# Start-up reordering: per-weight load semaphores, a staged high/low weight split, and a new arena layout for the staging buffers

A Trainium2 kernel in raw Bass, reviewed for correctness before it was run.

## The reference

~~~python
import numpy as np
import jax
import jax.numpy as jnp
def _softmax(x, axis=-1):
    return jax.nn.softmax(x, axis=axis)
def _gelu(x):
    return jax.nn.gelu(x, approximate=True)
def _silu(x):
    return jax.nn.silu(x)
def _sigmoid(x):
    return jax.nn.sigmoid(x)
def _layernorm(x, axis=-1, eps=1e-05):
    m = jnp.mean(x, axis=axis, keepdims=True)
    v = jnp.var(x, axis=axis, keepdims=True)
    return (x - m) / jnp.sqrt(v + eps)
def _scatter_add(tgt, idx, src, axis=0):
    return tgt.at[idx].add(src)
def _segment_sum(src, seg, n):
    return jax.ops.segment_sum(src, seg, n)
kernel_name = 'mk_adj_preln_d2_adj_r2_48e021'
def setup_inputs(seed: int=0):
    np.random.seed(seed)
    _w = jnp.asarray
    def _rec_inputs():
        import jax
        import jax.numpy as jnp
        _gk = jax.random.key(seed)
        x = -0.0001538 + 1 * jax.random.normal(jax.random.fold_in(_gk, 1), (16, 512, 384), jnp.float32)
        _a = jax.random.bernoulli(jax.random.fold_in(_gk, 2), 0.015625, (16, 512, 512))
        _a = jnp.logical_or(_a, jnp.swapaxes(_a, -1, -2))
        _a = jnp.logical_or(_a, jnp.eye(512, dtype=bool))
        adj = _a
        return (x, adj)
    x, adj = _rec_inputs()
    def _L0_gnn_setup():
        import jax, jax.numpy as jnp
        import numpy as np
        B, S, H = (4, 1024, 384)
        NUM_HEADS = 6
        HEAD_SIZE = H // NUM_HEADS
        NEG = -9000000000000000.0
        def _heads(x):
            b, s, _ = x.shape
            return x.reshape(b, s, NUM_HEADS, HEAD_SIZE).transpose(0, 2, 1, 3)
        key = jax.random.key(seed)
        ks = jax.random.split(key, 10)
        seq_inputs = jax.random.normal(ks[0], (B, S, H), dtype=jnp.float32)
        gm = jax.random.randint(ks[1], (B, S, S), 0, 2) > 0
        graph_mask = gm | jnp.eye(S, dtype=bool)[None]
        sc = 1.0 / np.sqrt(H)
        Wq = jax.random.normal(ks[2], (H, H), dtype=jnp.float32) * sc
        bq = jnp.zeros((H,), dtype=jnp.float32)
        Wk = jax.random.normal(ks[3], (H, H), dtype=jnp.float32) * sc
        bk = jnp.zeros((H,), dtype=jnp.float32)
        Wv = jax.random.normal(ks[4], (H, H), dtype=jnp.float32) * sc
        bv = jnp.zeros((H,), dtype=jnp.float32)
        Wf = jax.random.normal(ks[5], (H, H), dtype=jnp.float32) * sc
        bf = jnp.zeros((H,), dtype=jnp.float32)
        return {'seq_inputs': seq_inputs, 'Wq': Wq, 'bq': bq, 'Wk': Wk, 'bk': bk, 'Wv': Wv, 'bv': bv, 'Wf': Wf, 'bf': bf, 'graph_mask': graph_mask}
    _L0_gnn_all = _L0_gnn_setup()
    _L0_gnn_in = {k: v for k, v in _L0_gnn_all.items() if k in ('Wq', 'bq', 'Wk', 'bk', 'Wv', 'bv', 'Wf', 'bf')}
    del _L0_gnn_all
    def _L1_gnn_setup():
        import jax, jax.numpy as jnp
        import numpy as np
        ATT_HEAD = 12
        IN_DIM = 384
        OUT_DIM = IN_DIM // ATT_HEAD
        LEAKY_ALPHA = 0.2
        B, N = (8, 256)
        key = jax.random.key(seed)
        ks = jax.random.split(key, 8)
        feat_in = jax.random.normal(ks[0], (B, N, IN_DIM), dtype=jnp.float32)
        adj = jax.random.randint(ks[1], (B, N, N), 0, 2) > 0
        lim_W = float(np.sqrt(6.0 / (IN_DIM + OUT_DIM)))
        W = jax.random.uniform(ks[2], (ATT_HEAD, IN_DIM, OUT_DIM), minval=-lim_W, maxval=lim_W, dtype=jnp.float32)
        b = jnp.zeros((OUT_DIM,), dtype=jnp.float32)
        lim_w = float(np.sqrt(6.0 / (OUT_DIM + 1)))
        w_src = jax.random.uniform(ks[3], (ATT_HEAD, OUT_DIM, 1), minval=-lim_w, maxval=lim_w, dtype=jnp.float32)
        w_dst = jax.random.uniform(ks[4], (ATT_HEAD, OUT_DIM, 1), minval=-lim_w, maxval=lim_w, dtype=jnp.float32)
        std_H = float(np.sqrt(2.0 / (IN_DIM + IN_DIM)))
        H_w = jax.random.normal(ks[5], (IN_DIM, IN_DIM), dtype=jnp.float32) * std_H
        H_b = jax.random.normal(ks[6], (IN_DIM,), dtype=jnp.float32) * 0.01
        return {'feat_in': feat_in, 'adj': adj, 'W': W, 'b': b, 'w_src': w_src, 'w_dst': w_dst, 'H_w': H_w, 'H_b': H_b}
    _L1_gnn_all = _L1_gnn_setup()
    _L1_gnn_in = {k: v for k, v in _L1_gnn_all.items() if k in ('W', 'b', 'w_src', 'w_dst', 'H_w', 'H_b')}
    del _L1_gnn_all
    return {'x': x, 'adj': adj, 'L0_gnn_Wq': _L0_gnn_in['Wq'], 'L0_gnn_bq': _L0_gnn_in['bq'], 'L0_gnn_Wk': _L0_gnn_in['Wk'], 'L0_gnn_bk': _L0_gnn_in['bk'], 'L0_gnn_Wv': _L0_gnn_in['Wv'], 'L0_gnn_bv': _L0_gnn_in['bv'], 'L0_gnn_Wf': _L0_gnn_in['Wf'], 'L0_gnn_bf': _L0_gnn_in['bf'], 'L1_gnn_W': _L1_gnn_in['W'], 'L1_gnn_b': _L1_gnn_in['b'], 'L1_gnn_w_src': _L1_gnn_in['w_src'], 'L1_gnn_w_dst': _L1_gnn_in['w_dst'], 'L1_gnn_H_w': _L1_gnn_in['H_w'], 'L1_gnn_H_b': _L1_gnn_in['H_b']}
def reference(x, adj, L0_gnn_Wq, L0_gnn_bq, L0_gnn_Wk, L0_gnn_bk, L0_gnn_Wv, L0_gnn_bv, L0_gnn_Wf, L0_gnn_bf, L1_gnn_W, L1_gnn_b, L1_gnn_w_src, L1_gnn_w_dst, L1_gnn_H_w, L1_gnn_H_b):
    import jax
    import jax.numpy as jnp
    def _L0_gnn_ref(seq_inputs, Wq, bq, Wk, bk, Wv, bv, Wf, bf, graph_mask):
        import jax, jax.numpy as jnp
        import numpy as np
        B, S, H = (4, 1024, 384)
        NUM_HEADS = 6
        HEAD_SIZE = H // NUM_HEADS
        NEG = -9000000000000000.0
        def _heads(x):
            b, s, _ = x.shape
            return x.reshape(b, s, NUM_HEADS, HEAD_SIZE).transpose(0, 2, 1, 3)
        q = _heads(seq_inputs @ Wq + bq)
        k = _heads(seq_inputs @ Wk + bk)
        v = _heads(seq_inputs @ Wv + bv)
        scores = jnp.einsum('bhqd,bhkd->bhqk', q, k) / np.sqrt(HEAD_SIZE)
        bias = jnp.where(graph_mask, 0.0, NEG)[:, None]
        probs = jax.nn.softmax(scores + bias, axis=-1)
        ctx = jnp.einsum('bhqk,bhkd->bhqd', probs, v)
        ctx = ctx.transpose(0, 2, 1, 3).reshape(seq_inputs.shape[0], seq_inputs.shape[1], H)
        return ctx @ Wf + bf
    def _L1_gnn_ref(feat_in, adj, W, b, w_src, w_dst, H_w, H_b):
        import jax, jax.numpy as jnp
        import numpy as np
        ATT_HEAD = 12
        IN_DIM = 384
        OUT_DIM = IN_DIM // ATT_HEAD
        LEAKY_ALPHA = 0.2
        B, N = (8, 256)
        h = jnp.einsum('bnd,ade->bane', feat_in, W)
        th = jnp.tanh(h)
        attn_src = jnp.einsum('bane,aeo->bano', th, w_src)
        attn_dst = jnp.einsum('bane,aeo->bano', th, w_dst)
        attn = attn_src + jnp.swapaxes(attn_dst, 2, 3)
        attn = jnp.where(attn >= 0, attn, LEAKY_ALPHA * attn)
        mask = ~adj[:, None, :, :]
        attn = jnp.where(mask, jnp.float32(-999.0), attn)
        attn = jax.nn.softmax(attn, axis=-1)
        feat_out = jnp.einsum('banm,bame->bane', attn, h) + b
        feat_out = jnp.swapaxes(feat_out, 1, 2).reshape(feat_in.shape[0], feat_in.shape[1], -1)
        feat_out = jax.nn.elu(feat_out)
        gate = jax.nn.sigmoid(feat_in @ H_w.T + H_b)
        return gate * feat_out + (1.0 - gate) * feat_in
    h = jnp.maximum(_layernorm(x, axis=-1), 0.0)
    x = x + _L0_gnn_ref(h, L0_gnn_Wq, L0_gnn_bq, L0_gnn_Wk, L0_gnn_bk, L0_gnn_Wv, L0_gnn_bv, L0_gnn_Wf, L0_gnn_bf, adj)
    h = jnp.maximum(_layernorm(x, axis=-1), 0.0)
    x = x + _L1_gnn_ref(h, adj, L1_gnn_W, L1_gnn_b, L1_gnn_w_src, L1_gnn_w_dst, L1_gnn_H_w, L1_gnn_H_b)
    return x
_drawn_inputs = setup_inputs
def setup_inputs(seed=0):
    import zlib
    import numpy as np
    out = dict(_drawn_inputs(seed))
    spreads = {'L0_gnn_bq': (0.0, 0.8),
     'L0_gnn_bk': (0.0, 2.0),
     'L0_gnn_bv': (0.0, 0.1),
     'L0_gnn_bf': (0.0, 0.1),
     'L1_gnn_b': (0.0, 0.1)}
    factors = {'L1_gnn_w_src': 17.943, 'L1_gnn_H_b': 38.173}
    for name, (base, spread) in spreads.items():
        noise = np.random.default_rng([zlib.crc32(name.encode()), seed]).standard_normal(out[name].shape)
        drawn = base * np.exp(spread * noise) if base else spread * noise
        out[name] = jnp.asarray(drawn.astype(out[name].dtype))
    for name, factor in factors.items():
        out[name] = (out[name] * factor).astype(out[name].dtype)
    return out
~~~

## The kernel before

This version passed the check below.

Parts that the change does not touch are left out, as marked.

~~~python
from contextlib import ExitStack
import numpy as np
import concourse.bass as bass
from concourse import mybir
F32 = mybir.dt.float32
F32R = mybir.dt.float32r
BF16 = mybir.dt.bfloat16
U8 = mybir.dt.uint8
ALU = mybir.AluOpType
ACT = mybir.ActivationFunctionType
AX_X = mybir.AxisListType.X
START = 1
B, N, D = 16, 512, 384
P = 128
TT = N // P
FC = D // P
NH0, DH0 = 6, 64
NPAIR = NH0 // 2
NH1, DH1 = 12, 32
HG = P // DH1
NG = NH1 // HG
EPS = 1e-5
NEG = 9000000000000000.0
SCALE = 1.0 / DH0 ** 0.5
LEAKY = 0.2
DROW = 32
ROWS = DROW + NH1
def named(name, n):
    return [(name, i) for i in range(n)]
OPEN = named("norm1", TT) + [("q", 0), ("k", 0), ("q", 1), ("k", 1), ("v", 0)]
OWN = ([("q", 2), ("k", 2)] + named("adj", TT) + named("out", TT)
       + [("norm2", 0), ("norm2", 1), ("gate", 0), ("norm2", 2), ("norm2", 3)] + named("feat", FC)
       + named("tok", TT) + [("gate", 1), ("uq", 0), ("gate", 2), ("gate", 3)])
FIRST = OPEN + [("v", 1), ("v", 2), ("v", 3)]
TURN = OWN + OPEN + named("fin", TT) + [("v", 1), ("v", 2), ("v", 3)]
LAST = OWN + named("fin", TT)
# ... lines 37 to 48 left out
def build(nc, x, adj, wq, wk, wv, wf, w1, hw, bc, bf, hb, wsd, ident, pick_in, out):
    with ExitStack() as ctx:
        def sb(name, shape, dt=F32):
            return ctx.enter_context(nc.sbuf_tensor(name, shape, dt))
        def sem(name):
            return ctx.enter_context(nc.semaphore(name))
# ... lines 55 to 92 left out
        uqT = sb("uqT", [P, TT, ROWS])
        nqT = sb("nqT", [P, TT, NH1])
        u_den = sb("u_den", [P, TT, NG, HG, DH1])
        rden = sb("rden", [P, 2, NG, HG])
        KB = 256
        arena = sb("arena", [P, 50 * KB])
        def view(start_kb, *shape):
            n = int(np.prod(shape))
            v = arena[:, int(start_kb * KB):int(start_kb * KB) + n]
            if len(shape) == 1:
                return v
            names_ = "abc"[:len(shape)]
            return v.rearrange("p (%s) -> p %s" % (" ".join(names_), " ".join(names_)),
                               **{c: s for c, s in zip(names_, shape)})
        pT_early = [view(18, TT, N), view(0, TT, N)]
        pT_late = [view(26, TT, N), view(34, TT, N)]
        probs = [view(26, TT, N), view(34, TT, N), view(42, TT, N)]
        feat = view(26, FC, N)
        gate = view(0, TT, D)
        th = view(6, FC, N)
        numT = view(6, NG, N)
        h_tok = view(12, TT, D)
        fin_q = view(12, TT, D)
        t_ring = view(18, 2, N)
        edge = view(26, 8, N)
        denT = view(42, N)
        fin_f = view(44, 2, D)
        dd_rows = view(42, N)[0:ROWS]
        x_rows = view(44, N)[0:NH1]
        r_full = view(46, N)[0:NH1]
        stage = [view(4.5 * i, FC, D) for i in range(6)]
        pick_stage = view(30, NH1)
        def bank(name):
            return ctx.enter_context(nc.psum_tensor(name, [P, N], F32))
        work = [bank("work0"), bank("work1")]
        score = [bank("score0"), bank("score1")]
        turn = [bank("turn0"), bank("turn1")]
        acc = [bank("acc0"), bank("acc1")]
        rbank = score + turn
        consts_in = sem("consts_in")
        split_hi = sem("split_hi")
        setup_done = sem("setup_done")
        pool_setup = sem("pool_setup")
        x_loaded = sem("x_loaded")
        adj_loaded = sem("adj_loaded")
        res_loaded = sem("res_loaded")
        out_stored = sem("out_stored")
        stat_ready = sem("stat_ready")
        mean_ready = sem("mean_ready")
        var_ready = sem("var_ready")
        rstd_ready = sem("rstd_ready")
        shift_ready = sem("shift_ready")
        xn_ready = sem("xn_ready")
        hn_ready = sem("hn_ready")
        xb_ready = sem("xb_ready")
        mask_ready = sem("mask_ready")
        work_full = sem("work_full")
        work_drained = [sem("work_drained0"), sem("work_drained1")]
        hi_ready = sem("hi_ready")
        qk_high = sem("qk_high")
# ... lines 153 to 171 left out
        rlo_ready = sem("rlo_ready")
        r_spread = sem("r_spread")
        hu_ready = sem("hu_ready")
        relu_ready = sem("relu_ready")
        max_ready = sem("max_ready")
        edge_ready = sem("edge_ready")
        last_edge_ready = sem("last_edge_ready")
        agg_done = sem("agg_done")
        num_drained = sem("num_drained")
        den_drained = sem("den_drained")
        rden_ready = sem("rden_ready")
        pos_ready = sem("pos_ready")
        elu_exp = sem("elu_exp")
        diff_ready = sem("diff_ready")
        gated = sem("gated")
        out_ready = sem("out_ready")
        waits_passed = {e.engine: sem(f"waits_passed{i}")
                        for i, e in enumerate((nc.sync, nc.gpsimd, nc.vector, nc.tensor))}
        NCONST = 6 + 6
        def bank_of(g, *name):
            return work[place(g, *name)[0]]
        def mark_drained(ins, g, *name):
            ins.then_inc(work_drained[place(g, *name)[0]], 1)
        def drained(eng, g, *name):
            bank, before, _ = place(g, *name)
            eng.wait_ge(work_drained[bank], START + before + 1)
        def work_free(eng, g, *name):
            bank, before, _ = place(g, *name)
            eng.wait_ge(work_drained[bank], START + before)
        def prime(eng, *sems):
            for s in sems:
                eng.sem_inc(s, START)
        def settle(eng):
            eng.sem_inc(waits_passed[eng.engine], 1)
        def filled(eng, g, *name):
            eng.wait_ge(work_full, place(g, *name)[2] + 1)
        HI = 2 * TT + NPAIR
        STEPS = NG * TT
        block = ctx.enter_context(nc.Block())
        @block.sync
        def _(sp):
            for n, s in zip(names, stage):
                sp.dma_start(s, w_dram[n].rearrange("(c p) n -> p c n", p=P)).then_inc(consts_in, 16)
            for dst, src in ((ident_f[:], ident), (pick_stage, pick_in),
                             (bias_c[:], bc),
                             (bias_f[:], bf), (bias_h[:], hb),
                             (wsd_f[:], wsd.rearrange("(c p) n -> p c n", p=P))):
                sp.dma_start(dst, src).then_inc(consts_in, 16)
            def load_x(b):
                sp.dma_start(x_in[:], x[b].rearrange("(t p) d -> p t d", p=P)).then_inc(x_loaded, 16)
            def load_adj(b):
                sp.dma_start(adj_u8[:], adj[b].rearrange("(t p) n -> p t n", p=P)).then_inc(adj_loaded, 16)
            def load_res(b):
                sp.dma_start(xres[:], x[b].rearrange("(t p) d -> p t d", p=P)).then_inc(res_loaded, 16)
            def store(b):
                for t in range(TT):
                    sp.wait_ge(out_ready, START + b * TT + t + 1)
                    settle(sp)
                    sp.dma_start(out[b, t * P:(t + 1) * P, :], xres[:, t]).then_inc(out_stored, 16)
            load_x(0)
            load_adj(0)
            load_res(0)
            with sp.Fori(0, B - 1) as b:
                sp.wait_ge(hi_ready, b * HI + TT)
                settle(sp)
                load_x(b + 1)
                sp.wait_ge(mask_ready, b + 1)
                settle(sp)
                load_adj(b + 1)
                store(b)
                sp.wait_ge(out_stored, START + (b + 1) * 16 * TT)
                settle(sp)
                load_res(b + 1)
            store(B - 1)
            sp.wait_ge(out_stored, START + B * 16 * TT)
        @block.gpsimd
        def _(pool):
            prime(pool, out_stored, out_ready, gated, last_edge_ready)
            nc.gpsimd.memset(mhalf[:], -0.5).then_inc(pool_setup, 1)
            nc.gpsimd.memset(uq_rows[:], 0.0).then_inc(pool_setup, 1)
            nc.gpsimd.memset(u_den[:], 0.0).then_inc(pool_setup, 1)
            pool.wait_ge(pool_setup, 3)
            def make_mask(g):
                pool.wait_ge(adj_loaded, 16 * g + 16)
                settle(pool)
                for t in range(TT):
                    ins = nc.gpsimd.tensor_scalar(mask[:, t], adj_u8[:, t], -NEG, NEG, ALU.mult, ALU.add)
                ins.then_inc(mask_ready, 1)
            def normalise(g, h):
                pool.wait_ge(rinv_ready, START + g * NH0 + h + 1)
                settle(pool)
                for t in range(TT):
                    pr = probs[h % 3][:, t]
                    nc.gpsimd.tensor_scalar(pr, pr, rinv[:, h, t:t + 1], 1.0,
                                            ALU.mult, ALU.mult).then_inc(probs_ready, 1)
            def root(g, k):
                for t in range(TT):
# ... lines 269 to 271 left out
            def norm1(g):
                for t in range(TT):
                    pool.wait_ge(shift_ready, 2 * g * TT + t + 1)
                    settle(pool)
                    nc.gpsimd.tensor_scalar(x_in[:, t], x_in[:, t], rstd[:, t:t + 1], shift[:, t:t + 1],
                                            ALU.mult, ALU.add).then_inc(xn_ready, 1)
            def double_keys(g, p, before=None):
                n = g * NPAIR + p
                pool.wait_ge(qk_high, n * 2 + 2)
# ... lines 281 to 284 left out
                for i in range(2):
                    lo, o = i * DH0, (1 - i) * DH0
                    nc.gpsimd.tensor_scalar(kh[o:o + DH0, s, i], kh[lo:lo + DH0, s, i].bitcast(F32), 1.0, 1.0,
                                            ALU.mult, ALU.mult).then_inc(k_twice, 1)
                    pool.wait_ge(k_twice, n * 2 + i + 1)
                    settle(pool)
            def make_gate(b, t):
                pool.wait_ge(tanh_ready, b * TT + t + 1)
                settle(pool)
                nc.gpsimd.tensor_scalar(gate[:, t], gate[:, t], 0.5, 0.5, ALU.mult, ALU.add).then_inc(gate_ready, 1)
            def times_u(b, c):
                if c == 0:
# ... lines 297 to 299 left out
                nc.gpsimd.tensor_tensor(h, h, uqT[:, c, 0:NH1].unsqueeze(2).to_broadcast([P, NH1, DH1]),
                                        ALU.mult).then_inc(hu_ready, 1)
            def last_edge(b, n):
                pool.wait_ge(max_ready, b * STEPS + n + 1)
                if n >= 2:
                    pool.wait_ge(agg_done, b * STEPS + n - 1)
                nc.gpsimd.tensor_tensor(edge[:, (n * HG + HG - 1) % 8], t_ring[:, n % 2], adjT[:, n % TT],
                                        ALU.mult).then_inc(last_edge_ready, 1)
            def add_out(b, t):
                n = b * TT + t
                pool.wait_ge(diff_ready, START + n + 1)
                pool.wait_ge(out_ready, START + n)
                nc.gpsimd.tensor_tensor(fin_g[:], fin_q[:, t], gate[:, t], ALU.mult).then_inc(gated, 1)
                pool.wait_ge(gated, START + n + 1)
                nc.gpsimd.tensor_tensor(xres[:, t], fin_g[:], xres[:, t], ALU.add).then_inc(out_ready, 1)
            def graph(b, more):
# ... lines 316 to 332 left out
                for t in range(TT):
                    nc.gpsimd.tensor_scalar(hn[:, t], hn[:, t], 1.0, 1.0, ALU.add, ALU.mult).then_inc(h2p_ready, 1)
                if more:
                    root(b + 1, 0)
# ... lines 337 to 349 left out
                add_out(b, 0)
                if more:
                    normalise(b + 1, 0)
                add_out(b, 1)
                add_out(b, 2)
                add_out(b, 3)
            root(0, 0)
            norm1(0)
            make_mask(0)
            double_keys(0, 0, (mask_ready, 1))
            double_keys(0, 1)
            normalise(0, 0)
            with pool.Fori(0, B - 1) as b:
                graph(b, True)
            graph(B - 1, False)
        @block.scalar
        def _(act):
            prime(act, num_drained, pT_ready[1])
            act.wait_ge(consts_in, 16 * NCONST)
            for n, s in zip(names, stage):
                nc.scalar.activation(w_hi[n][:], s, ACT.Copy, scale=-SCALE if n == "wq" else 1.0).then_inc(split_hi, 1)
            act.wait_ge(setup_done, 1)
            def norm2(b, t):
                act.wait_ge(shift_ready, (2 * b + 1) * TT + t + 1)
                nc.scalar.activation(hn[:, t], xres[:, t], ACT.Relu,
                                     bias=shift[:, t:t + 1], scale=rstd[:, t:t + 1]).then_inc(hn_ready, 1)
            def turned_high(g, name, t):
                filled(act, g, name, t)
                nc.scalar.activation(hT_hi[:, :, t * P:(t + 1) * P],
                                     bank_of(g, name, t)[:, 0:D].rearrange("p (c n) -> p c n", c=FC),
                                     ACT.Relu).then_inc(hi_ready, 1)
            def qk_hi(g, p, name):
                s, col = p % 2, "qk".index(name) * NPAIR + p
                filled(act, g, name, p)
                ps = bank_of(g, name, p)
                for i in range(2):
                    lo, hi = i * DH0, (i + 1) * DH0
                    ins = nc.scalar.activation((qs if name == "q" else kh)[lo:hi, s, i], ps[lo:hi], ACT.Identity,
                                               bias=bias_c[lo:hi, col:col + 1])
                ins.then_inc(qk_high, 1)
            def value(g, t):
                filled(act, g, "v", t)
                mark_drained(nc.scalar.activation(v_tok[:, t], bank_of(g, "v", t)[:, 0:D], ACT.Copy), g, "v", t)
            def exps(g, h, tiles=range(TT)):
                for t in tiles:
# ... lines 395 to 400 left out
                    if t == 0:
                        act.wait_ge(rinv_ready, START + g * NH0)
                    nc.scalar.activation(probs[h % 3][:, t], sm[:, i % 2], ACT.Exp, scale=-1.0,
                                         bias=nmax[:, h, t:t + 1],
                                         accum_out=rsum[:, h, t:t + 1]).then_inc(exp_ready, 1)
            def pT_copy(b, h, c):
                if h == 1 and c == 1:
                    act.wait_ge(gated, START + b * TT)
                if h in (2, 3) and c == 1:
                    act.wait_ge(ctx_full, b * NPAIR + 1)
                act.wait_ge(turn_full, (b * NH0 + h) * TT + c + 1)
                nc.scalar.activation((pT_early if h < 4 else pT_late)[h % 2][:, c], turn[1][:],
                                     ACT.Copy).then_inc(pT_ready[1], 1)
            def ctx_high(b, p):
                act.wait_ge(ctx_full, b * NPAIR + p + 1)
                nc.scalar.activation(ctx_hi[:, p], acc[p % 2][:], ACT.Identity,
                                     bias=bias_c[:, 2 * NPAIR + p:2 * NPAIR + p + 1]).then_inc(hi_ready, 1)
            def adj_copy(b, c):
                filled(act, b, "adj", c)
# ... lines 420 to 426 left out
            def tanh_gate(b, t):
                drained(act, b, "gate", t)
                nc.scalar.activation(gate[:, t], gate[:, t], ACT.Tanh, scale=0.5).then_inc(tanh_ready, 1)
            def maxima(b, n):
                g, c = n // TT, n % TT
                h = g * HG + HG - 1
                if c == 0:
                    act.wait_ge(r_spread, b * NH1 + h + 1)
                act.wait_ge(last_edge_ready, START + b * STEPS + max(n - 1, 0))
                nc.scalar.activation(t_ring[:, n % 2], rbank[HG - 1][:], ACT.Relu, bias=nqT[:, c, h:h + 1]
# ... lines 437 to 440 left out
            def sums_copy(b, g):
                act.wait_ge(agg_done, b * STEPS + (g + 1) * TT)
                nc.scalar.activation(numT[:, g], acc[0][:], ACT.Copy).then_inc(num_drained, 1)
            def graph(b, more):
                def turn_and_exps(h):
# ... lines 446 to 482 left out
                nc.scalar.activation(uq_rows[DROW:ROWS], dd_rows[DROW:ROWS], ACT.Exp,
                                     scale=LEAKY - 1.0).then_inc(rows_ready, 1)
                act.wait_ge(logits_used, b + 1)
                nc.scalar.activation(r_full, x_rows, ACT.Exp, scale=1.0 - LEAKY)
                nc.scalar.activation(r_rows[0:NH1], x_rows, ACT.Exp, scale=1.0 - LEAKY).then_inc(rows_ready, 1)
                tanh_gate(b, 1)
                drained(act, b, "uq", 0)
# ... lines 490 to 503 left out
                        sums_copy(b, n // TT - 1)
                if more:
                    act.wait_ge(agg_done, b * STEPS + STEPS - 1)
                    exps(b + 1, 0, (0,))
                sums_copy(b, NG - 1)
                if more:
                    exps(b + 1, 0, (1, 2))
                for t in range(TT):
                    elu(b, t)
                    if more and t == TT - 1:
                        value(b + 1, 1)
                    if more:
                        i = t + 3
                        exps(b + 1, i // TT, (i % TT,))
                if more:
                    value(b + 1, 2)
                    value(b + 1, 3)
                    exps(b + 1, 1, (3,))
            for t in range(TT):
                turned_high(0, "norm1", t)
            for p in range(2):
                qk_hi(0, p, "q")
                qk_hi(0, p, "k")
            for t in range(TT):
                value(0, t)
            exps(0, 0)
            exps(0, 1)
            with act.Fori(0, B - 1) as b:
                graph(b, True)
            graph(B - 1, False)
        @block.vector
        def _(dve):
            prime(dve, diff_ready, smax_ready, edge_ready, rinv_ready, pT_ready[0], *work_drained)
            nc.vector.memset(r_rows[:].bitcast(F32), 0.0)
            nc.vector.memset(kl[:].bitcast(F32), 0.0)
            dve.wait_ge(consts_in, 16 * NCONST)
            nc.vector.tensor_copy(ident_b[:], ident_f[:])
            nc.vector.tensor_copy(pick[:], pick_stage)
            nc.vector.tensor_scalar(bias_c[:, 0:NPAIR], bias_c[:, 0:NPAIR], -SCALE, None, ALU.mult)
            for i, (n, s) in enumerate(zip(names, stage)):
                dve.wait_ge(split_hi, i + 1)
                ins = nc.vector.scalar_tensor_tensor(out=w_lo[n][:], in0=s, scalar=-SCALE if n == "wq" else 1.0,
                                                     in1=w_hi[n][:].bitcast(F32), op0=ALU.mult, op1=ALU.subtract)
            ins.then_inc(setup_done, 1)
            dve.wait_ge(setup_done, 1)
            def tile_stats(g, k, t):
                nc.vector.bn_stats(stats[:, t], (xres if k else x_in)[:, t]).then_inc(stat_ready, 1)
            def mean(g, k, t):
                dve.wait_ge(stat_ready, (2 * g + k) * TT + t + 1)
                settle(dve)
                nc.vector.bn_aggr(mv[:, t], stats[:, t]).then_inc(mean_ready, 1)
            def variance(g, k, t):
                dve.wait_ge(mean_ready, (2 * g + k) * TT + t + 1)
                nc.vector.tensor_scalar(var[:, t:t + 1], mv[:, t, 1:2], EPS, None, ALU.add).then_inc(var_ready, 1)
            def shifts(g, k, t):
                dve.wait_ge(rstd_ready, (2 * g + k) * TT + t + 1)
                nc.vector.scalar_tensor_tensor(out=shift[:, t:t + 1], in0=mv[:, t, 0:1], scalar=-1.0,
                                               in1=rstd[:, t:t + 1], op0=ALU.mult, op1=ALU.mult
                                               ).then_inc(shift_ready, 1)
            def turned_low(g, k, name, t):
                dve.wait_ge(hi_ready, g * HI + k * (TT + NPAIR) + t + 1)
                s = slice(t * P, (t + 1) * P)
                mark_drained(nc.vector.scalar_tensor_tensor(
                    out=hT_lo[:, :, s], in0=bank_of(g, name, t)[:, 0:D].rearrange("p (c n) -> p c n", c=FC),
                    scalar=0.0, in1=hT_hi[:, :, s].bitcast(F32), op0=ALU.max, op1=ALU.subtract), g, name, t)
            def qk_low(g, p, name):
                s, w = p % 2, "qk".index(name)
                col = w * NPAIR + p
                dve.wait_ge(qk_high, (g * NPAIR + p) * 2 + w + 1)
                ps = bank_of(g, name, p)
                for i in range(2):
                    lo, hi = i * DH0, (i + 1) * DH0
                    o = (1 - i) * DH0
                    dst = qs[o:o + DH0, s, i] if w == 0 else kl[lo:hi, s, i]
                    ins = nc.vector.scalar_tensor_tensor(out=dst, in0=ps[lo:hi], scalar=bias_c[lo:hi, col:col + 1],
                                                         in1=(qs, kh)[w][lo:hi, s, i].bitcast(F32),
                                                         op0=ALU.add, op1=ALU.subtract)
                mark_drained(ins, g, name, p)
            def maxima(g, h, tiles=range(TT)):
# ... lines 583 to 593 left out
            def pT_copy(b, h, c):
                if h == 1 and c == 0:
                    dve.wait_ge(gated, START + b * TT)
                if h in (2, 3) and c == 0:
                    dve.wait_ge(ctx_full, b * NPAIR + 1)
                dve.wait_ge(turn_full, (b * NH0 + h) * TT + c + 1)
                nc.vector.tensor_copy((pT_early if h < 4 else pT_late)[h % 2][:, c],
                                      turn[0][:]).then_inc(pT_ready[0], 1)
            def ctx_low(b, p):
                dve.wait_ge(hi_ready, b * HI + TT + p + 1)
                nc.vector.scalar_tensor_tensor(out=ctx_lo[:, p], in0=acc[p % 2][:],
                                               scalar=bias_c[:, 2 * NPAIR + p:2 * NPAIR + p + 1],
                                               in1=ctx_hi[:, p].bitcast(F32),
                                               op0=ALU.add, op1=ALU.subtract).then_inc(ctx_ready, 1)
            def residual(b, t):
                filled(dve, b, "out", t)
# ... lines 610 to 615 left out
            def edges(b, n):
                g, c = n // TT, n % TT
                for j in range(HG - 1):
                    if c == 0:
                        dve.wait_ge(r_spread, b * NH1 + g * HG + j + 1)
                    if j == 0 and n >= 2:
                        dve.wait_ge(agg_done, b * STEPS + n - 1)
                    q = DROW + g * HG + j
                    nc.vector.scalar_tensor_tensor(out=edge[:, (n * HG + j) % 8], in0=rbank[j][:],
                                                   scalar=uqT[:, c, q:q + 1], in1=adjT[:, c],
                                                   op0=ALU.max, op1=ALU.mult).then_inc(edge_ready, 1)
            def inverse_den(b, t):
                filled(dve, b, "fin", t)
# ... lines 629 to 637 left out
            def positive(b, t):
                drained(dve, b, "fin", t)
                dve.wait_ge(gated, START + b * TT)
                nc.vector.scalar_tensor_tensor(out=fin_q[:, t], in0=fin_f[:, t % 2], scalar=0.0, in1=hn[:, t],
                                               op0=ALU.max, op1=ALU.subtract).then_inc(pos_ready, 1)
            def difference(b, t):
                dve.wait_ge(elu_exp, b * TT + t + 1)
                nc.vector.scalar_tensor_tensor(out=fin_q[:, t], in0=fin_f[:, t % 2], scalar=1.0,
                                               in1=fin_q[:, t], op0=ALU.min, op1=ALU.add).then_inc(diff_ready, 1)
            def graph(b, more):
                def turn_and_maxima(h, after_copy=None, between=lambda: None):
                    pT_copy(b, h, 0)
                    if after_copy is not None:
# ... lines 651 to 709 left out
                nc.vector.tensor_tensor(dstat[DROW:ROWS, 1:2], dstat[DROW:ROWS, 0:1], dstat[DROW:ROWS, 1:2],
                                        ALU.subtract).then_inc(dstat_step, 1)
                dve.wait_ge(dstat_step, s0 + 3)
                nc.vector.tensor_copy(dstat[0:NH1, 0:2], dstat[DROW:ROWS, 0:2]).then_inc(dstat_step, 1)
                nc.vector.tensor_scalar(dd_rows[DROW:ROWS], rows[DROW:ROWS], dstat[DROW:ROWS, 0:1], None,
                                        ALU.subtract).then_inc(dstat_step, 1)
                dve.wait_ge(dstat_step, s0 + 5)
                nc.vector.tensor_scalar(x_rows, rows[0:NH1], dstat[0:NH1, 0:1], dstat[0:NH1, 1:2],
# ... lines 718 to 726 left out
                nc.vector.tensor_tensor(r_rows[DROW:ROWS], r_full, r_rows[0:NH1].bitcast(F32),
                                        ALU.subtract).then_inc(rlo_ready, 1)
                gate_sum(b, 2)
                drained(dve, b, "uq", 0)
# ... lines 731 to 751 left out
                    if t < TT:
                        inverse_den(b, t)
                    if more and t > 0:
                        maxima(b + 1, (t + 2) // TT, ((t + 2) % TT,))
                    if t < TT:
                        divide(b, t)
                    if more and t == 2:
                        inverse(b + 1, 0)
                    if t > 0:
                        difference(b, t - 1)
                    if t < TT:
                        positive(b, t)
                if more:
                    maxima(b + 1, 1, (3,))
            dve.wait_ge(x_loaded, 16)
            for step in (tile_stats, mean, variance, shifts):
                for t in range(TT):
                    step(0, 0, t)
            for t in range(TT):
                turned_low(0, 0, "norm1", t)
            for p in range(2):
                qk_low(0, p, "q")
                qk_low(0, p, "k")
            dve.wait_ge(mask_ready, 1)
            maxima(0, 0)
            maxima(0, 1, [0])
            inverse(0, 0)
            maxima(0, 1, range(1, TT))
            with dve.Fori(0, B - 1) as b:
                graph(b, True)
            graph(B - 1, False)
        @block.tensor
        def _(pe):
            pe.wait_ge(setup_done, 1)
            def three(ps, l_hi, l_lo, r_hi, r_lo, chunks=range(FC)):
                for c in chunks:
                    for i, (l, r) in enumerate(((l_hi, r_hi), (l_hi, r_lo), (l_lo, r_hi))):
                        ins = nc.tensor.matmul(ps, l(c), r(c), start=(c == 0 and i == 0),
                                               stop=(c == FC - 1 and i == 2))
                return ins
            def cols(t, lo, hi=None):
                return lambda c: t[:, c, lo:lo + P]
            def whole(t):
                return lambda c: t[:, c, :]
            def turn_norm(g, k, name, t):
                work_free(pe, g, name, t)
                pe.wait_ge((xn_ready, hn_ready)[k], g * TT + t + 1)
                for c in range(FC):
                    ins = nc.tensor.transpose(bank_of(g, name, t)[:, c * P:(c + 1) * P],
                                              (x_in, hn)[k][:, t, c * P:(c + 1) * P], ident_f[:])
                ins.then_inc(work_full, 1)
            def by_feature(g, name, w, c):
                work_free(pe, g, name, c)
                three(bank_of(g, name, c)[:], cols(w_hi[w], c * P), cols(w_lo[w], c * P), whole(hT_hi),
                      whole(hT_lo)).then_inc(work_full, 1)
            def by_node(g, name, l_hi, l_lo, w, t, chunks=range(FC)):
                if 0 in chunks:
                    work_free(pe, g, name, t)
                ins = three(bank_of(g, name, t)[:, 0:D], cols(l_hi, t * P), cols(l_lo, t * P), whole(w_hi[w]),
                            whole(w_lo[w]), chunks)
                if FC - 1 in chunks:
                    ins.then_inc(work_full, 1)
            def hT_ready(g, name):
# ... lines 815 to 820 left out
            def scores(g, h, tiles=range(TT)):
                s, i = (h // 2) % 2, h % 2
                for t in tiles:
                    n = h * TT + t
                    if i == 0 and t == 0:
                        drained(pe, g, "q", h // 2)
                        drained(pe, g, "k", h // 2)
                        pe.wait_ge(k_twice, (g * NPAIR + h // 2 + 1) * 2)
                    if n < 2:
                        if not isinstance(g, int):
# ... lines 831 to 845 left out
            def context(b, p, c):
# ... lines 847 to 850 left out
                if p == 2 and c == 0:
                    pe.wait_ge(ctx_ready, b * NPAIR + 1)
                pe.wait_ge(pT_ready[c % 2], START + b * NH0 * 2 + (2 * p + 1) * 2 + c // 2 + 1)
                for i in range(2):
# ... lines 855 to 868 left out
            def logits(b, c):
                pe.wait_ge(th_ready, b * FC + c + 1)
                ins = nc.tensor.matmul(acc[1][0:ROWS], wsd_f[:, c], th[:, c], start=(c == 0), stop=(c == FC - 1))
                if c == FC - 1:
# ... lines 873 to 906 left out
            def turn_sums(b, t):
# ... lines 908 to 912 left out
                for g in range(NG):
                    nc.tensor.transpose(ps[:, g * P:(g + 1) * P], numT[:, g, t * P:(t + 1) * P], ident_f[:])
                nc.tensor.transpose(ps[:, D:N], denT[:, t * P:(t + 1) * P], ident_f[:]).then_inc(work_full, 1)
            def graph(b, more):
                def turn_and_scores(h):
# ... lines 918 to 922 left out
                turn_and_scores(1)
                query_key(b, 2, "k")
                turn_adj(b, 0)
                for c in range(TT):
                    context(b, 0, c)
                turn_adj(b, 1)
                turn_and_scores(2)
                turn_adj(b, 2)
                turn_adj(b, 3)
                turn_and_scores(3)
                for c in range(TT):
                    turn_probs(b, 4, c)
                    context(b, 1, c)
                turn_probs(b, 5, 0)
                for c in range(TT):
                    if c + 1 < TT:
                        turn_probs(b, 5, c + 1)
                    context(b, 2, c)
                for chunks in ((0, 1), (2,)):
                    if chunks == (2,):
                        pe.wait_ge(ctx_ready, (b + 1) * NPAIR)
                    else:
                        pe.wait_ge(ctx_ready, b * NPAIR + 2)
                    for t in (0, 1):
                        by_node(b, "out", ctx_hi, ctx_lo, "wf", t, chunks)
                for t in (2, 3):
                    by_node(b, "out", ctx_hi, ctx_lo, "wf", t)
                turn_norm(b, 1, "norm2", 0)
                turn_norm(b, 1, "norm2", 1)
                drained(pe, b, "norm2", 0)
                gate_product(b, 0)
                turn_norm(b, 1, "norm2", 2)
                turn_norm(b, 1, "norm2", 3)
                hT_ready(b, "norm2")
                by_feature(b, "feat", "w1", 0)
                by_feature(b, "feat", "w1", 1)
                logits(b, 0)
                by_feature(b, "feat", "w1", 2)
                logits(b, 1)
                logits(b, 2)
# ... lines 963 to 970 left out
                for c in range(TT):
                    ins = nc.tensor.transpose(bank_of(b, "uq", 0)[:, c * ROWS:(c + 1) * ROWS],
                                              uq_rows[:, c * P:(c + 1) * P], ident_f[0:ROWS, 0:ROWS])
                ins.then_inc(work_full, 1)
                gate_product(b, 2)
# ... lines 976 to 994 left out
                        query_key(b + 1, (n - 3) // 2, "kq"[n % 2])
                    if n == 7:
                        values(b + 1, 0)
                if more:
                    scores(b + 1, 0, (2,))
                for t in range(TT):
                    turn_sums(b, t)
                    if more and t == TT - 1:
                        values(b + 1, 1)
                    if more:
                        scores(b + 1, (t + 3) // TT, ((t + 3) % TT,))
                if more:
                    values(b + 1, 2)
                    values(b + 1, 3)
                    scores(b + 1, 1, (3,))
            for t in range(TT):
                turn_norm(0, 0, "norm1", t)
            hT_ready(0, "norm1")
            for p in range(2):
                query_key(0, p, "q")
                query_key(0, p, "k")
            for t in range(TT):
                values(0, t)
            scores(0, 0)
            scores(0, 1)
            with pe.Fori(0, B - 1) as b:
                graph(b, True)
            graph(B - 1, False)
def host_layout(a):
    def rep(v):
        return np.ascontiguousarray(np.broadcast_to(v, (P, D)))
    wsd = np.zeros((D, ROWS), np.float32)
    for h in range(NH1):
        wsd[h * DH1:(h + 1) * DH1, h] = a["L1_gnn_w_src"][h, :, 0]
        wsd[h * DH1:(h + 1) * DH1, DROW + h] = a["L1_gnn_w_dst"][h, :, 0]
    pick = np.zeros((P, NH1), np.float32)
    for h in range(NH1):
        pick[h, h] = 1.0
        pick[DROW + h, h] = 1.0
    return {
        "x": a["x"], "adj": a["adj"],
        "wq": a["L0_gnn_Wq"], "wk": a["L0_gnn_Wk"], "wv": a["L0_gnn_Wv"], "wf": a["L0_gnn_Wf"],
        "w1": a["L1_gnn_W"].transpose(1, 0, 2).reshape(D, D), "hw": a["L1_gnn_H_w"].T,
        "bc": np.concatenate([a["L0_gnn_b" + n].reshape(FC, P).T for n in "qkv"]
                             + [np.tile(a["L1_gnn_b"], HG)[:, None]], axis=1),
        "bf": rep(a["L0_gnn_bf"]),
        "hb": rep(a["L1_gnn_H_b"]),
        "wsd": wsd, "ident": np.eye(P, dtype=np.float32),
        "pick_in": pick,
    }
def kernel(**inputs):
# ... lines 1046 to 1050 left out
    for name, v in arrays.items():
        v = np.ascontiguousarray(v)
        feed["in_" + name] = v
        aps[name] = nc.dram_tensor("in_" + name, v.shape, mybir.dt.from_np(v.dtype), kind="ExternalInput").ap()
    out = nc.dram_tensor("out_x", (B, N, D), F32, kind="ExternalOutput").ap()
# ... lines 1056 to 1059 left out
~~~

## The change

The change shortens the time before the first graph's work begins. The first graph's `x` is loaded first, each weight signals its own load semaphore, and the high/low split of each weight is placed just before its first use. The query, key and value weights are split around the first layer norm, while `wf`, `w1` and `hw` are split after the first two heads' softmax work. The staging buffers move within the arena so that late weights can stay there while `probs[0]` and `probs[1]` are being filled.

~~~diff
--- before.py
+++ after.py
@@ -119,20 +119,22 @@
         fin_f = view(44, 2, D)
         dd_rows = view(42, N)[0:ROWS]
         x_rows = view(44, N)[0:NH1]
         r_full = view(46, N)[0:NH1]
-        stage = [view(4.5 * i, FC, D) for i in range(6)]
-        pick_stage = view(30, NH1)
+        stage = {n: view(at, FC, D) for n, at in zip(names, (0, 4.5, 9, 13.5, 18, 42))}
+        pick_stage = view(47, NH1)
         def bank(name):
             return ctx.enter_context(nc.psum_tensor(name, [P, N], F32))
         work = [bank("work0"), bank("work1")]
         score = [bank("score0"), bank("score1")]
         turn = [bank("turn0"), bank("turn1")]
         acc = [bank("acc0"), bank("acc1")]
         rbank = score + turn
+        weight_in = {n: sem(n + "_in") for n in names}
         consts_in = sem("consts_in")
+        consts_ready = sem("consts_ready")
         split_hi = sem("split_hi")
-        setup_done = sem("setup_done")
+        split = sem("split")
         pool_setup = sem("pool_setup")
         x_loaded = sem("x_loaded")
         adj_loaded = sem("adj_loaded")
         res_loaded = sem("res_loaded")
@@ -186,9 +188,9 @@
         gated = sem("gated")
         out_ready = sem("out_ready")
         waits_passed = {e.engine: sem(f"waits_passed{i}")
                         for i, e in enumerate((nc.sync, nc.gpsimd, nc.vector, nc.tensor))}
-        NCONST = 6 + 6
+        NCONST = 6
         def bank_of(g, *name):
             return work[place(g, *name)[0]]
         def mark_drained(ins, g, *name):
             ins.then_inc(work_drained[place(g, *name)[0]], 1)
@@ -209,15 +211,11 @@
         STEPS = NG * TT
         block = ctx.enter_context(nc.Block())
         @block.sync
         def _(sp):
-            for n, s in zip(names, stage):
-                sp.dma_start(s, w_dram[n].rearrange("(c p) n -> p c n", p=P)).then_inc(consts_in, 16)
-            for dst, src in ((ident_f[:], ident), (pick_stage, pick_in),
-                             (bias_c[:], bc),
-                             (bias_f[:], bf), (bias_h[:], hb),
-                             (wsd_f[:], wsd.rearrange("(c p) n -> p c n", p=P))):
-                sp.dma_start(dst, src).then_inc(consts_in, 16)
+            def load_weights(*which):
+                for n in which:
+                    sp.dma_start(stage[n], w_dram[n].rearrange("(c p) n -> p c n", p=P)).then_inc(weight_in[n], 16)
             def load_x(b):
                 sp.dma_start(x_in[:], x[b].rearrange("(t p) d -> p t d", p=P)).then_inc(x_loaded, 16)
             def load_adj(b):
                 sp.dma_start(adj_u8[:], adj[b].rearrange("(t p) n -> p t n", p=P)).then_inc(adj_loaded, 16)
@@ -228,9 +226,14 @@
                     sp.wait_ge(out_ready, START + b * TT + t + 1)
                     settle(sp)
                     sp.dma_start(out[b, t * P:(t + 1) * P, :], xres[:, t]).then_inc(out_stored, 16)
             load_x(0)
+            for dst, src in ((ident_f[:], ident), (pick_stage, pick_in), (bias_c[:], bc), (bias_f[:], bf),
+                             (bias_h[:], hb), (wsd_f[:], wsd.rearrange("(c p) n -> p c n", p=P))):
+                sp.dma_start(dst, src).then_inc(consts_in, 16)
+            load_weights("wq", "wk", "wv")
             load_adj(0)
+            load_weights("wf", "w1", "hw")
             load_res(0)
             with sp.Fori(0, B - 1) as b:
                 sp.wait_ge(hi_ready, b * HI + TT)
                 settle(sp)
@@ -364,12 +367,12 @@
             graph(B - 1, False)
         @block.scalar
         def _(act):
             prime(act, num_drained, pT_ready[1])
-            act.wait_ge(consts_in, 16 * NCONST)
-            for n, s in zip(names, stage):
-                nc.scalar.activation(w_hi[n][:], s, ACT.Copy, scale=-SCALE if n == "wq" else 1.0).then_inc(split_hi, 1)
-            act.wait_ge(setup_done, 1)
+            def weight_high(n):
+                act.wait_ge(weight_in[n], 16)
+                nc.scalar.activation(w_hi[n][:], stage[n], ACT.Copy,
+                                     scale=-SCALE if n == "wq" else 1.0).then_inc(split_hi, 1)
             def norm2(b, t):
                 act.wait_ge(shift_ready, (2 * b + 1) * TT + t + 1)
                 nc.scalar.activation(hn[:, t], xres[:, t], ACT.Relu,
                                      bias=shift[:, t:t + 1], scale=rstd[:, t:t + 1]).then_inc(hn_ready, 1)
@@ -518,35 +521,38 @@
                 if more:
                     value(b + 1, 2)
                     value(b + 1, 3)
                     exps(b + 1, 1, (3,))
+            weight_high("wq")
+            weight_high("wk")
             for t in range(TT):
                 turned_high(0, "norm1", t)
+            weight_high("wv")
+            act.wait_ge(consts_ready, 1)
             for p in range(2):
                 qk_hi(0, p, "q")
                 qk_hi(0, p, "k")
             for t in range(TT):
                 value(0, t)
             exps(0, 0)
             exps(0, 1)
+            for n in ("wf", "w1", "hw"):
+                weight_high(n)
+            act.wait_ge(split, len(names))
             with act.Fori(0, B - 1) as b:
                 graph(b, True)
             graph(B - 1, False)
         @block.vector
         def _(dve):
             prime(dve, diff_ready, smax_ready, edge_ready, rinv_ready, pT_ready[0], *work_drained)
             nc.vector.memset(r_rows[:].bitcast(F32), 0.0)
             nc.vector.memset(kl[:].bitcast(F32), 0.0)
-            dve.wait_ge(consts_in, 16 * NCONST)
-            nc.vector.tensor_copy(ident_b[:], ident_f[:])
-            nc.vector.tensor_copy(pick[:], pick_stage)
-            nc.vector.tensor_scalar(bias_c[:, 0:NPAIR], bias_c[:, 0:NPAIR], -SCALE, None, ALU.mult)
-            for i, (n, s) in enumerate(zip(names, stage)):
+            def weight_low(n):
+                i = names.index(n)
                 dve.wait_ge(split_hi, i + 1)
-                ins = nc.vector.scalar_tensor_tensor(out=w_lo[n][:], in0=s, scalar=-SCALE if n == "wq" else 1.0,
-                                                     in1=w_hi[n][:].bitcast(F32), op0=ALU.mult, op1=ALU.subtract)
-            ins.then_inc(setup_done, 1)
-            dve.wait_ge(setup_done, 1)
+                nc.vector.scalar_tensor_tensor(out=w_lo[n][:], in0=stage[n], scalar=-SCALE if n == "wq" else 1.0,
+                                               in1=w_hi[n][:].bitcast(F32), op0=ALU.mult,
+                                               op1=ALU.subtract).then_inc(split, 1)
             def tile_stats(g, k, t):
                 nc.vector.bn_stats(stats[:, t], (xres if k else x_in)[:, t]).then_inc(stat_ready, 1)
             def mean(g, k, t):
                 dve.wait_ge(stat_ready, (2 * g + k) * TT + t + 1)
@@ -766,24 +772,35 @@
             dve.wait_ge(x_loaded, 16)
             for step in (tile_stats, mean, variance, shifts):
                 for t in range(TT):
                     step(0, 0, t)
+            dve.wait_ge(consts_in, 16 * NCONST)
+            nc.vector.tensor_copy(ident_b[:], ident_f[:])
+            nc.vector.tensor_copy(pick[:], pick_stage)
+            nc.vector.tensor_scalar(bias_c[:, 0:NPAIR], bias_c[:, 0:NPAIR], -SCALE, None,
+                                    ALU.mult).then_inc(consts_ready, 1)
+            dve.wait_ge(consts_ready, 1)
+            weight_low("wq")
+            weight_low("wk")
             for t in range(TT):
                 turned_low(0, 0, "norm1", t)
+            weight_low("wv")
             for p in range(2):
                 qk_low(0, p, "q")
                 qk_low(0, p, "k")
             dve.wait_ge(mask_ready, 1)
             maxima(0, 0)
             maxima(0, 1, [0])
             inverse(0, 0)
             maxima(0, 1, range(1, TT))
+            for n in ("wf", "w1", "hw"):
+                weight_low(n)
             with dve.Fori(0, B - 1) as b:
                 graph(b, True)
             graph(B - 1, False)
         @block.tensor
         def _(pe):
-            pe.wait_ge(setup_done, 1)
+            pe.wait_ge(consts_in, 16 * NCONST)
             def three(ps, l_hi, l_lo, r_hi, r_lo, chunks=range(FC)):
                 for c in chunks:
                     for i, (l, r) in enumerate(((l_hi, r_hi), (l_hi, r_lo), (l_lo, r_hi))):
                         ins = nc.tensor.matmul(ps, l(c), r(c), start=(c == 0 and i == 0),
@@ -937,8 +954,9 @@
                 for c in range(TT):
                     if c + 1 < TT:
                         turn_probs(b, 5, c + 1)
                     context(b, 2, c)
+                pe.wait_ge(split, len(names))
                 for chunks in ((0, 1), (2,)):
                     if chunks == (2,):
                         pe.wait_ge(ctx_ready, (b + 1) * NPAIR)
                     else:
@@ -1009,15 +1027,18 @@
                     scores(b + 1, 1, (3,))
             for t in range(TT):
                 turn_norm(0, 0, "norm1", t)
             hT_ready(0, "norm1")
+            pe.wait_ge(split, 2)
             for p in range(2):
                 query_key(0, p, "q")
                 query_key(0, p, "k")
+            pe.wait_ge(split, 3)
             for t in range(TT):
                 values(0, t)
             scores(0, 0)
             scores(0, 1)
+            pe.wait_ge(consts_ready, 1)
             with pe.Fori(0, B - 1) as b:
                 graph(b, True)
             graph(B - 1, False)
 def host_layout(a):
~~~

## The check

The check is the build for the chip, then a run in the instruction-level simulator with its race detector on. The run must end, and the outputs must be finite and agree with the reference within bounds. The ways it can end:

A. it passes
B. a data race: two accesses to the same memory (SBUF, PSUM or DRAM) that nothing orders, a PSUM bank conflict among them
C. a semaphore race: a wait that different increments can meet, or an increment or clear that is not ordered with a wait and can change what the wait sees
D. deadlock or hang: instructions wait on each other for ever, whether the build finds the cycle, the simulator stops, or the run times out
E. NaN or inf turns up in an output or on the way
F. wrong values: finite, but they differ from the reference by more than the check allows
G. a read of memory that was never written or still holds another tile's data, or an access out of bounds
H. the build refuses the kernel: no space, an operand or instruction that the hardware rules do not allow, or a check of the builder such as low-precision accumulation
I. the chip stops the program with an error

## The review, before the run

**Arena overlap (highest risk).** The stages now occupy, in KB: wq 0–4.5, wk 4.5–9, wv 9–13.5, wf 13.5–18, w1 18–22.5 and hw 42–46.5. `pick_stage` sits at 47. The prologue writes only `probs[0]` (26–34) and `probs[1]` (34–42), through `exps(0, 0)`, `exps(0, 1)` and `normalise(0, 0)`. These do not intersect any stage. The old hw stage reached 27, so the hw move was needed.

**First writes over stages in graph 0.**
- ACT's `exps` for head 2 write 42–50, and its `pT_copy` for head 0 writes into 18–26. Both follow `act.wait_ge(split, len(names))`, so all six DVE stage reads are finished. The pick read is covered by ACT's `consts_ready` wait.
- DVE's `pT_copy(0, 0, 0)` writes 18–20, which is part of the w1 stage. ACT's read of w1 is covered because `weight_low("hw")` waits for `split_hi >= 6`.
- DVE's own read of w1 is followed by that write with program order alone. The old self-wait on `setup_done` is gone from this point. This is write-after-read on one in-order engine; the stale-data case in the Trainium skill's VectorE page is read-after-write. It is the least trusted place: `add_out` does use a self-wait before reusing `fin_g`, so a strict detector might object.
- The wq and wk regions are reused by `pT_early[1]` only after a chain through `split`, PE and back to DVE.

**Constants.**
- Six DMAs give 96, matching `16 * NCONST` with `NCONST = 6`.
- PE waits for `consts_in` directly before using `ident_f`.
- `ident_b`, `pick` and the scaled `bias_c` precede `consts_ready`. ACT takes that wait before `qk_hi`, and DVE takes it before `qk_low`.
- PE's `split >= 2` already implies `consts_ready`, because DVE waits for it before the first split.
- The memsets of `kl` and `r_rows` also complete before `consts_ready`. This replaces the old self-ordering for later writes by DVE and ACT.

**Weights.**
- Each `weight_in[n]` gets one DMA of 16 and is awaited at 16.
- ACT increments `split_hi` in the order wq, wk, wv, wf, w1, hw. Assuming the omitted `names` has that order, as the `build` arguments suggest, `names.index(n) + 1` matches.
- DVE increments `split` to 2 before `turned_low`, to 3 before `qk_low`, and to 6 before its loop.
- PE waits for 2 before `query_key`, 3 before `values` and 6 before "out", which comes before feat and gate. `w_hi` reaches PE transitively through `split_hi`.
- `split` is never cleared, so the constant wait inside `Fori` passes on every later trip.

**Deadlock.**
- DVE's statistics need only `x_loaded` and Pool's `root(0, 0)`, and neither needs constants.
- ACT splits wq and wk before `turned_high`, and DVE does so before `turned_low`. PE's third norm transpose needs a drained bank, which follows from those.
- DVE's wv split waits for ACT's, which comes after `turned_high(3)` and depends on nothing later.
- ACT's late splits follow `exps(0, 1)`, whose maxima precede DVE's late splits. ACT's final wait for 6 needs only increments ACT has already enabled. No cycle exists.

**DMA and reuse.** The order of the first loads changes, but `x_loaded`, `adj_loaded` and `res_loaded` still rise by 16 per graph. `load_x(b + 1)` is still gated by `hi_ready`, whose count does not include weight splits.

**Build.** The last hw float ends at 11904 and pick runs 12032–12044 in an arena of 12800 floats. All shown uses of `setup_done` are replaced. The six `weight_in` semaphores plus a net one more are modest against the 256 on the core, of which some are reserved.

**Numerics and PSUM.** The split arithmetic, the `-SCALE` factors and the `drained`/`filled` protocol are unchanged. No new unwritten read appears.

Chances: A 0.69, B 0.19, C 0.02, D 0.03, E 0.01, F 0.02, G 0.01, H 0.02, I 0.01.

Forecast: A

## The result

The version failed with a data race.

~~~text
RaceCondition: Single-core race (core 0)
WRITE(arena) without proper synchronization with prior op READ(arena) which is DVE instruction #55, but this WRITE is only synchronized with DVE instructions through #53.
Prior Instruction I-1570 : DVE TensorScalarPtr wait:S[split_hi]>=5 out=[dt.float32r@w1_lo_set:[[1152, 128], [1, 1152]]] in=[dt.float32@arena_set+4608:[[12800, 128], [1, 1152]], 1, dt.float32@w1_hi_set:[[1152, 128], [1, 1152]]] op0=AluOpType.mult reverse0=False op1=AluOpType.subtract reverse1=False apply_transpose=False is_tensor_scalar_addr=False is_scalar_tensor_tensor=True is_tensor_tensor_scan=False negate_second_output=False  update:S[split]++1
Current Instruction I-1585 : DVE TensorCopy wait:S[turn_full]>=R[DVE_tmp_1582] out=[dt.float32@arena_set+4608:[[12800, 128], [1, 512]]] in=[dt.float32@turn0_set:[[512, 128], [1, 512]]]  update:S[pT_ready0]++1
~~~

## The repair

A later version passed the same check. Against the failing version:

~~~diff
--- before.py
+++ after.py
@@ -788,18 +788,19 @@
                 qk_low(0, p, "q")
                 qk_low(0, p, "k")
             dve.wait_ge(mask_ready, 1)
             maxima(0, 0)
             maxima(0, 1, [0])
             inverse(0, 0)
             maxima(0, 1, range(1, TT))
             for n in ("wf", "w1", "hw"):
                 weight_low(n)
+            dve.wait_ge(split, len(names))
             with dve.Fori(0, B - 1) as b:
                 graph(b, True)
             graph(B - 1, False)
         @block.tensor
         def _(pe):
             pe.wait_ge(consts_in, 16 * NCONST)
             def three(ps, l_hi, l_lo, r_hi, r_lo, chunks=range(FC)):
                 for c in chunks:
                     for i, (l, r) in enumerate(((l_hi, r_hi), (l_hi, r_lo), (l_lo, r_hi))):
~~~

## Why

**The fault.** DVE reads the w1 staging buffer in its prologue and overwrites the same floats at the start of its loop, with no semaphore wait between the two that covers the read.

The read is `weight_low("w1")`. Its stage is `view(18, FC, D)`, and with `KB = 256` it starts at float 18 × 256 = 4608 and runs for 1152 floats. The tool's prior instruction matches: it reads `arena_set+4608`, writes `w1_lo_set`, and waits for `split_hi>=5`, so "w1" has index 4 in `names`.

The write is a 512-float `TensorCopy` from `turn0_set` to `arena_set+4608`. That is DVE's `pT_copy` with `c = 0` into `pT_early[0]`, which is `view(18, TT, N)`. Head 0 fits, as it is the first such copy after the prologue; the call for it lies in lines left out.

The copy's own wait is on `turn_full`, and that chain leads back to before the late splits. The hw split's wait on `split_hi` also lies between the two, but ACT's `weight_high` calls wait for no late DVE split. PE turns `probs[0]`, which Pool's `normalise(0, 0)` scaled after `rinv_ready`. DVE's `inverse(0, 0)` gives that increment before `weight_low("wf")`. PE's earlier waits on `split` ask for only 2 and 3; its wait for 6 comes after `context(b, 2, c)`. ACT's wait for 6 orders ACT's own later work but nothing that this first copy waits for.

So only DVE program order separates read and write, and the detector does not accept that. "Through #53" fits this reading: if wf is #54 and w1 #55, #53 is the last instruction before the late splits. DVE could have learnt of #53 from its waits on `split_hi`, since ACT splits wf after `exps(0, 1)`. The bodies of `maxima` and `exps` are left out, so this count is an inference.

**What removed the protection.** With w1 at index 4, the old layout `view(4.5 * i, FC, D)` also put its stage at 18 KB. The overlap with `pT_early[0]` is therefore old. The old constant and weight set-up on DVE ended with `ins.then_inc(setup_done, 1)` and `dve.wait_ge(setup_done, 1)`, so DVE waited for its own last split before going on. The change dropped that wait. It gave ACT and PE a wait for all six splits and DVE none. Moving hw and `pick_stage` has nothing to do with this failure.

**The repair.** The one new line, `dve.wait_ge(split, len(names))`, stands between the last `weight_low` and DVE's loop. Each split adds 1 to `split` on completion, so the value 6 means that all six have finished, the w1 read included. Every DVE `pT_copy` shown comes after that wait. This is a real completion order and the counterpart of the removed `setup_done` wait, so it cures the missing order. It cannot deadlock, because DVE itself issues all six increments beforehand. The repaired version passed, so no other race, value fault or hang was left for this check to find.

## On a chip

Nothing shown settles whether a chip would be harmed. The Trainium skill's VectorE page (VectorE: DVE Perf Modes) measures stale data for a same-engine read-after-write with no wait and says that one intervening DVE op removes it; this is a write-after-read, and the code puts at least the hw split between the two. Harm therefore looks unlikely, and the checker's objection is the only effect shown.

## The review in hindsight

The review found the exact pair and the cause, called it "the least trusted place", and still chose A with B at 0.19. The step that went wrong is: "This is write-after-read on one in-order engine; the stale-data case in the Trainium skill's VectorE page is read-after-write." That bears on whether a chip would go wrong, and does not settle even that. The check asks whether something orders the two accesses, and the review, though it saw that a strict detector might object, leaned without evidence towards program order on DVE being enough.

The code spoke against that. The version that passed had DVE wait for its own `setup_done`, and the diff deletes the line. In `add_out`, `pool.wait_ge(out_ready, START + n)` makes Pool wait for its own earlier read of `fin_g` before writing it again, which is the same hazard on one engine; the review cited `add_out` and then discounted it. It also credited `consts_ready` with replacing "the old self-ordering" for the memsets, so it treated a self-wait as needed in one place and optional in the other.

The tracing of `split` for ACT and PE, the overlaps and the counts found no other fault, and the passing repair agrees with them.

## What to carry to other kernels

When a change replaces one set-up semaphore by several finer ones, list every engine that waited on the old one, the engine that raised it included, and find the new wait that covers each of its later accesses. An engine's wait on its own semaphore may be the only thing that orders its read of a buffer before its later write to it. In this run the race detector did not accept DVE program order as that order. When such a pair turns up, trace back the later instruction's waits, and those that its engine passed between the two accesses, and see whether any of them follows the earlier access's completion.
